# A change to a kernel

A Trainium2 kernel in raw Bass. Each change is traced through the code before it is run; then its result is given, and at the end why.

## The inputs

From the reference program:

~~~python
kernel_name = 'mk_prb_d1_jaxref_r8_3fcf5b'
~~~

The reference program's inputs, by name, type and shape:

~~~text
L0_attn_x: float32 [2, 512, 512]
L0_attn_Wq: float32 [4096, 512]
L0_attn_Wk: float32 [1024, 512]
L0_attn_Wv: float32 [1024, 512]
L0_attn_Wo: float32 [512, 4096]
L0_ffn_router_w: float32 [512, 16]
L0_ffn_router_b: float32 [16]
L0_ffn_router_bias: float32 [16]
L0_ffn_ew1: float32 [16, 512, 128]
L0_ffn_eb1: float32 [16, 128]
L0_ffn_ew2: float32 [16, 512, 128]
L0_ffn_eb2: float32 [16, 128]
L0_ffn_ew3: float32 [16, 128, 512]
L0_ffn_eb3: float32 [16, 512]
L0_ffn_sw1: float32 [512, 256]
L0_ffn_sb1: float32 [256]
L0_ffn_sw2: float32 [512, 256]
L0_ffn_sb2: float32 [256]
L0_ffn_sw3: float32 [256, 512]
L0_ffn_sb3: float32 [512]
~~~

## The kernel

This version passes the check below. Parts that the changes do not touch are left out, as marked.

~~~python
from contextlib import ExitStack
import numpy as np
import concourse.bass as bass
from concourse import mybir
F32 = mybir.dt.float32
F32R = mybir.dt.float32r
BF16 = mybir.dt.bfloat16
ALU = mybir.AluOpType
ACT = mybir.ActivationFunctionType
AX_X = mybir.AxisListType.X
P = 128
B, T, D = 2, 512, 512
TB = T // P
NB = B * TB
HC = D // P
HEADS, KV = 32, 8
G = HEADS // KV
E, GROUPS, TOPG, TOPK = 16, 4, 2, 2
EG = E // GROUPS
SLOTS = E + 2
PAIRS = SLOTS // 2
EPS = 1e-5
BIG = 3.0e38
MASKED = -1.0e38
TR_BANKS, ROUTE_BANK, GATE_BANKS = (5, 6), 7, (4, 5)
LT_BANKS = (3, 4)
UP_BANKS, LIN_BANKS, DOWN_BANKS = (0, 1), (2, 3), (4, 5, 6, 7)
B3_BANKS = UP_BANKS + LIN_BANKS
S_BANKS, PROJ_BANK, OUT_BANK, PT_BANKS, OT_BANK = (0, 1, 2), 3, 4, (5, 6), 7
FIRST_Q_BANKS, FIRST_KV_BANKS, FIRST_KT_BANK = (0, 1, 4, 5), (2, 3), 6
SHARE = [((0, 1), (2, 3)), ((0, 1), (2, 3)), ((0,), (1,), (2,), (3,)), ((0,), (1,), (2,), (3,))]
HALVES = [((0,), (1,)), ((0,), (1,)), ((0, 1), (2, 3)), ((0, 1), (2, 3))]
USES = 12
USE0 = [0, 2, 4, 8]
TRS = 10
TR0 = [0, 1, 3, 6]
Q_SLOT, Q_ORDER = (4, 0, 1, 3), (1, 2, 5, 6)
K_SLOT, K_ORDER, V_SLOT, V_ORDER = 2, 3, 4, 4
def wait_count(eng, sem, value):
    if not isinstance(value, int) or value > 0:
        eng.wait_ge(sem, value)
def count(per_step, g, b, k):
    return (2 * per_step) * g + (per_step * b + k)
def block_before(g, b, i, n=1):
    i -= n
    return (g, b, i) if i >= 0 else (g, 0, i + TB) if b else (g - 1, 1, i + TB)
def build(nc, x, wq, wk, wv, wo, experts, eb3, router_w, router_b, router_bias,
          q_cos, q_sin, k_rot, out):
    gate_rows = nc.dram_tensor("gate_rows", (E, B * T), F32).ap()
    xt = x.rearrange("(n p) d -> n p d", p=P)
    ot = out.rearrange("(n p) d -> n p d", p=P)
    with ExitStack() as ctx:
        def sb(name, shape, dt=F32, stack=ctx):
            return stack.enter_context(nc.sbuf_tensor(name, shape, dt))
        def sem(name):
            return ctx.enter_context(nc.semaphore(name))
        y = sb("y", [P, NB, D])
        xT_hi = sb("xT_hi", [P, HC, B * T], F32R)
        xT_lo = sb("xT_lo", [P, HC, B * T], F32R)
        ident = sb("ident", [P, P])
        ident16 = sb("ident16", [P, P], BF16)
# ... lines 62 to 65 left out
        bank = [ctx.enter_context(nc.psum_tensor(f"bank{i}", [P, 512], F32)) for i in range(8)]
# ... lines 67 to 89 left out
        before = sb("before", [P, E, E], stack=early)
        gates = sb("gates", [P, NB, P], stack=early)
        gT = sb("gT", [P, B * T], stack=early)
# ... lines 93 to 130 left out
        xn_ready, xT_psum, xT_hi_ok, xT_ok = sem("xn_ready"), sem("xT_psum"), sem("xT_hi_ok"), sem("xT_ok")
        lT_psum, lT_copied = sem("lT_psum"), sem("lT_copied")
        rw_ok, logits_ok, shifted_ok, exp_ok = sem("rw_ok"), sem("logits_ok"), sem("shifted_ok"), sem("exp_ok")
        gates_ok, gT_psum, gT_copied, gT_ok = sem("gates_ok"), sem("gT_psum"), sem("gT_copied"), sem("gT_ok")
        gate_stored, b3_psum, b3_added = sem("gate_stored"), sem("b3_psum"), sem("b3_added")
        eraw_in = [sem(f"eraw_in{s}") for s in range(2)]
        gate_in = [sem(f"gate_in{s}") for s in range(2)]
        ones_ok = sem("ones_ok")
        ew_hi_ok, ew_split = sem("ew_hi_ok"), sem("ew_split")
        up_psum, silu_ok, lin_ok, h_ok = sem("up_psum"), sem("silu_ok"), sem("lin_ok"), sem("h_ok")
        h_hi_ok, h_split, down_psum, down_added = sem("h_hi_ok"), sem("h_split"), sem("down_psum"), sem("down_added")
        tables_in = sem("tables_in")
        raw_in = [sem(f"raw_in{s}") for s in range(5)]
# ... lines 144 to 153 left out
        EXPERTS_DONE = NB * PAIRS
        @block.sync
        def _(sp):
            def load(slot, src):
                sp.dma_start(raw[:, slot, :], src).then_inc(raw_in[slot], 16)
            for n in range(NB):
                sp.dma_start(y[:, n, :], xt[n]).then_inc(x_in[n], 16)
            sp.dma_start(rw[:, :, :], router_w.rearrange("(c p) e -> p c e", p=P)).then_inc(small_in, 16)
            sp.dma_start(rb[:, 0, :], router_b.partition_broadcast(P)).then_inc(small_in, 16)
            sp.dma_start(rb[:, 1, :], router_bias.partition_broadcast(P)).then_inc(small_in, 16)
            sp.wait_ge(b3_zero, 1)
            sp.dma_start(b3[0:E + 1, :], eb3).then_inc(small_in, 16)
            for s in range(2):
                sp.dma_start(eraw[:, s, :], experts[s]).then_inc(eraw_in[s], 16)
            for h in range(G):
                load(Q_SLOT[h], wq[h])
            load(K_SLOT, wk[0])
            sp.dma_start(qc[:, :], q_cos).then_inc(tables_in, 16)
            sp.dma_start(qs[:, :], q_sin).then_inc(tables_in, 16)
            sp.dma_start(kr[:, :, :, :], k_rot).then_inc(tables_in, 16)
            sp.wait_ge(gT_copied, 1)
            sp.dma_start(gate_rows, gT[0:E, :]).then_inc(gate_stored, 16)
            sp.wait_ge(gate_stored, 16)
            with sp.Fori(1, PAIRS) as q:
                for s in range(2):
                    sp.wait_ge(ew_split, 6 * q + (s - 1))
                    sp.dma_start(eraw[:, s, :], experts[bass.ds(2 * q + s, 1), :, :].rearrange("a p n -> (a p) n"))\
                      .then_inc(eraw_in[s], 16)
                for s in range(2):
                    sp.wait_ge(lin_ok, 4 * q + (s - 1))
                    sp.dma_start(gate[:, s, :], gate_rows[bass.ds(2 * q + (s - 2), 1), :].partition_broadcast(P)
                                 .rearrange("p a t -> p (a t)")).then_inc(gate_in[s], 16)
            sp.wait_ge(w_split, 1)
            load(V_SLOT, wv[0])
            def key_head(g, more):
                def row(t, n):
                    return t[bass.ds(n, 1), :, :].rearrange("a p n -> (a p) n")
                for c, order in enumerate((Q_ORDER[1], Q_ORDER[2], K_ORDER, Q_ORDER[3])):
                    sp.wait_ge(w_split, 6 * g + order)
                    load(c, row(wo, G * g + c))
                if more:
                    sp.wait_ge(w_split, 6 * g + V_ORDER)
                    load(Q_SLOT[0], row(wq, G * g + G))
                    sp.wait_ge(wo_split, 4 * g + 1)
                    load(Q_SLOT[1], row(wq, G * g + (G + 1)))
                    sp.wait_ge(wo_split, 4 * g + 3)
                    load(Q_SLOT[2], row(wq, G * g + (G + 2)))
                    load(K_SLOT, row(wk, g + 1))
                    sp.wait_ge(wo_split, 4 * g + 4)
                    load(Q_SLOT[3], row(wq, G * g + (G + 3)))
                    sp.wait_ge(w_split, 6 * g + (6 + Q_ORDER[0]))
                    load(V_SLOT, row(wv, g + 1))
            with sp.Fori(0, KV - 1) as g:
                key_head(g, True)
            key_head(KV - 1, False)
            for n in range(NB):
                sp.wait_ge(o_added, 8 * (KV - 1) + n + 1)
                sp.dma_start(ot[n], y[:, n, :]).then_inc(stored, 16)
            sp.wait_ge(stored, 16 * NB)
        @block.gpsimd
        def _(pool):
# ... lines 215 to 227 left out
            def split(hi, lo, src, hi_ok, lo_ok, n):
                nc.gpsimd.tensor_scalar(hi, src, 1.0, 1.0, ALU.mult, ALU.mult).then_inc(hi_ok, 1)
                pool.wait_ge(hi_ok, n)
                nc.gpsimd.tensor_tensor(lo, src, hi.bitcast(F32), ALU.subtract).then_inc(lo_ok, 1)
            def expert_weights(q):
                for s in range(2):
                    pool.wait_ge(eraw_in[s], 16 * q + 16)
                    wait_count(pool, up_psum, 4 * q + (s - 1))
                    wait_count(pool, silu_ok, 4 * q + (s - 1))
                    wait_count(pool, lin_ok, 4 * q + (s - 1))
                    pool.sem_inc(pool_free, 1)
                    nc.gpsimd.tensor_copy(ebias[:, s, :], eraw[:, s, 3 * D:3 * D + 2])
# ... lines 240 to 250 left out
            def add_q(g, b, h):
                pool.wait_ge(q_turned, count(4, g, b, h + 1))
                wait_count(pool, q_split, count(4, g, b, h))
                nc.gpsimd.tensor_tensor(rot[:, 2, :], rot[:, 0, :], rot[:, 1, :], ALU.add).then_inc(q_summed, 1)
            def add_k(g, b, i):
                pool.wait_ge(k_turned, count(2, g, b, i + 1))
                nc.gpsimd.tensor_tensor(ksum[:, 2 * i:2 * i + 2, :], krot[:, 0], krot[:, 1], ALU.add)\
                    .then_inc(k_summed, 1)
            def split_q(g, h, used):
                wait_count(pool, q_psum, used)
                pool.wait_ge(raw_in[Q_SLOT[h]], 32 * g + 16)
                pool.sem_inc(pool_free, 1)
                split(wq_hi[:, h, :], wq_lo[:, h, :], raw[:, Q_SLOT[h], :], w_hi_ok, w_split, 6 * g + Q_ORDER[h])
            def split_kv(g, kv, used):
                slot, order = ((K_SLOT, K_ORDER), (V_SLOT, V_ORDER))[kv]
                wait_count(pool, kv_psum, used)
                pool.wait_ge(raw_in[slot], 32 * g + (16, 32)[kv])
                pool.sem_inc(pool_free, 1)
                src = raw[:, slot, :].rearrange("p (c o) -> p c o", c=HC)
                split(wkv_hi[:, :, kv, :], wkv_lo[:, :, kv, :], src, w_hi_ok, w_split, 6 * g + order)
            def normalise(g, b, i):
                pool.wait_ge(rsum_ok, count(4, g, b, i + 1))
                pool.sem_inc(pool_free, 1)
                for h in range(G):
                    row = prob[:, i % 2, h, 0:P * (i + 1)]
                    last = nc.gpsimd.tensor_scalar(row, row, rsum[:, G * i + h:G * i + h + 1], 1.0, ALU.mult, ALU.mult)
                last.then_inc(prob_ok, 1)
# ... lines 278 to 285 left out
            def step(g, b, more):
                ng, nb = (g, 1) if b == 0 else (g + 1, 0)
                feeds = more or b == 0
                for i in range(TB):
                    if feeds and i:
                        add_q(ng, nb, i - 1)
                    normalise(g, b, i)
                    if feeds and i < 2:
                        add_k(ng, nb, i)
                    if feeds and i == TB - 1:
                        add_q(ng, nb, i)
                    if more:
# ... lines 298 to 304 left out
                            split_q(g + 1, 2, count(4, g, 1, 3))
                        if (b, i) == (1, 0):
                            split_q(g + 1, 3, count(4, g, 1, 4))
            with pool.Fori(0, KV - 1) as g:
                step(g, 0, True)
                step(g, 1, True)
            step(KV - 1, 0, False)
            step(KV - 1, 1, False)
        @block.scalar
        def _(act):
            act.wait_ge(var_ready, 1)
            nc.scalar.activation(lnt[:, 1, :], lnt[:, 0, :], ACT.Sqrt).then_inc(std_ready, 1)
            for n in range(B * HC):
                c, b = n % HC, n // HC
                act.wait_ge(xT_psum, n + 1)
                nc.scalar.activation(xT_hi[:, c, b * T:(b + 1) * T], bank[TR_BANKS[n % 2]][:, :], ACT.Copy)\
                    .then_inc(xT_hi_ok, 1)
            act.wait_ge(lT_psum, 1)
            for j in range(B):
                last = nc.scalar.activation(lT[:, j * T:(j + 1) * T], bank[LT_BANKS[j]][0:E, :], ACT.Copy)
            last.then_inc(lT_copied, 1)
            act.wait_ge(shifted_ok, 1)
            nc.scalar.activation(score, score, ACT.Exp).then_inc(exp_ok, 1)
            def gates_in_rows():
                act.wait_ge(gT_psum, 1)
                for j in range(2):
                    last = nc.scalar.activation(gT[:, j * T:(j + 1) * T], bank[GATE_BANKS[j]][:, :], ACT.Copy)
                last.then_inc(gT_copied, 1)
            def pair(q):
                for t in range(4):
                    s, b = t % 2, t // 2
                    act.wait_ge(up_psum, 4 * q + (t + 1))
                    wait_count(act, h_ok, 4 * q + (t - 1))
                    nc.scalar.activation(act_out[:, t % 2, :], bank[UP_BANKS[t % 2]][:, :], ACT.Silu,
                                         bias=ebias[:, s, 0:1]).then_inc(silu_ok, 1)
                    act.wait_ge(h_ok, 4 * q + (t + 1))
                    nc.scalar.activation(h_hi[:, s, b, :], hid[:, t % 2, :], ACT.Copy).then_inc(h_hi_ok, 1)
            pair(0)
            gates_in_rows()
            with act.Fori(1, PAIRS) as q:
                pair(q)
            def hi_q(g, b, h):
                act.wait_ge(q_summed, count(4, g, b, h + 1))
                nc.scalar.activation(q_hi[:, b, h, :], rot[:, 2, :], ACT.Copy).then_inc(q_hi_ok, 1)
            def hi_v(g, b, i, at=PROJ_BANK):
                act.wait_ge(k_turned, count(2, g, b, i + 1))
                if i == 0:
                    wait_count(act, pv_done, count(TRS, g, b, TR0[TB - 1] + 2 - 2 * TRS))
                src = bank[at].rearrange("p (n k o) -> p n k o", n=2, k=2)[:, :, 1, :]
                nc.scalar.activation(v_hi[:, b, 2 * i:2 * i + 2, :], src, ACT.Copy).then_inc(v_hi_ok, 1)
            def hi_kT(g, b, at=PROJ_BANK):
                act.wait_ge(kT_psum, count(1, g, b, 1))
                nc.scalar.activation(kT_hi[:, b, :], bank[at][:, :], ACT.Copy).then_inc(kT_hi_ok, 1)
            def exps(g, b, i, m):
                use = USE0[i] + m
                act.wait_ge(max_ok, count(USES, g, b, use + 1))
                for k, h in enumerate(SHARE[i][m]):
                    col = slice(G * i + h, G * i + h + 1)
                    last = nc.scalar.activation(prob[:, i % 2, h, 0:P * (i + 1)],
                                                bank[S_BANKS[use % 3]][:, 256 * k:256 * k + P * (i + 1)], ACT.Exp,
                                                bias=nmax[:, col], accum_out=psum_row[:, col])
                last.then_inc(exps_ok, 1)
            def hi_oT(pg, pb, pi):
                act.wait_ge(pv_done, count(TRS, pg, pb, TR0[pi] + pi + 1))
                wait_count(act, o_psum, count(4 * G, pg, pb, G * (pi - 1)))
                nc.scalar.activation(oT_hi[:, pi % 2], bank[OT_BANK].rearrange("p (h t) -> p h t", h=G), ACT.Copy)\
                    .then_inc(oT_hi_ok, 1)
            def hi_pT(g, b, n):
                act.wait_ge(pT_psum, count(TRS, g, b, n + 1))
                wait_count(act, pv_done, count(TRS, g, b, n - 1))
                nc.scalar.activation(pT_hi[:, n % 2, :], bank[PT_BANKS[n % 2]][:, :], ACT.Copy).then_inc(pT_hi_ok, 1)
            hi_v(0, 0, 0, FIRST_KV_BANKS[0])
            hi_v(0, 0, 1, FIRST_KV_BANKS[1])
# ... lines 378 to 382 left out
            def hi_wo(g, c):
                if not isinstance(g, int) or g > 0:
                    act.wait_ge(o_psum, 32 * g + (c - 3))
                act.wait_ge(raw_in[c], 32 * g + 32)
                nc.scalar.activation(wo_hi[:, c, :], raw[:, c, :], ACT.Copy).then_inc(wo_hi_ok, 1)
            def slot(g, b, i, more, begun):
                following = (g, 1) if b == 0 else (g + 1, 0)
# ... lines 390 to 434 left out
            def key_head(g, more, first=False):
                for n in range(B * TB):
                    slot(g, n // TB, n % TB, more, n > 0 or not first)
# ... lines 438 to 441 left out
            for j in range(TB):
                hi_pT(KV - 1, 1, TR0[TB - 1] + j)
            hi_oT(KV - 1, 1, TB - 1)
        @block.vector
        def _(dve):
            done = [0]
            def link(ins):
                done[0] += 1
                ins.then_inc(chain, 1)
                dve.wait_ge(chain, done[0])
# ... lines 452 to 461 left out
            var, std, inv, tmp = (lnt[:, k, :] for k in range(4))
            nc.vector.tensor_scalar(var, mv[:, :, 1], EPS, None, ALU.add).then_inc(var_ready, 1)
            dve.wait_ge(std_ready, 1)
            link(nc.vector.reciprocal(inv, std))
            link(nc.vector.tensor_tensor(tmp, inv, inv, ALU.mult))
            link(nc.vector.tensor_tensor(tmp, tmp, var, ALU.mult))
            link(nc.vector.tensor_scalar(tmp, tmp, -0.5, 1.5, ALU.mult, ALU.add))
            link(nc.vector.tensor_tensor(inv, inv, tmp, ALU.mult))
            for n in range(NB):
                nc.vector.tensor_scalar(xn[:, n, :], y[:, n, :], mv[:, n, 0:1], inv[:, n:n + 1],
                                        ALU.subtract, ALU.mult).then_inc(xn_ready, 1)
            dve.wait_ge(small_in, 64)
            link(nc.vector.tensor_copy(rw_hi[:, :, :], rw[:, :, :]))
            nc.vector.tensor_tensor(rw_lo[:, :, :], rw[:, :, :], rw_hi[:, :, :].bitcast(F32), ALU.subtract)\
                .then_inc(rw_ok, 1)
            link(nc.vector.tensor_copy(b3_hi[:, :], b3[:, :]))
            link(nc.vector.tensor_tensor(b3_lo[:, :], b3[:, :], b3_hi[:, :].bitcast(F32), ALU.subtract))
            for n in range(B * HC):
                c, b = n % HC, n // HC
                span = slice(b * T, (b + 1) * T)
                dve.wait_ge(xT_hi_ok, n + 1)
                nc.vector.tensor_tensor(xT_lo[:, c, span], bank[TR_BANKS[n % 2]][:, :], xT_hi[:, c, span].bitcast(F32),
                                        ALU.subtract).then_inc(xT_ok, 1)
            def hidden(q, t):
                s, b = t % 2, t // 2
                h = hid[:, t % 2, :]
                dve.wait_ge(up_psum, 4 * q + (t + 1))
                if b == 0:
                    if isinstance(q, int):
                        dve.wait_ge(ones_ok, 1)
                    else:
                        dve.wait_ge(gate_in[s], 16 * q)
                nc.vector.scalar_tensor_tensor(h, bank[LIN_BANKS[t % 2]][:, :], ebias[:, s, 1:2],
                                               gate[:, s, b * T:(b + 1) * T], ALU.add, ALU.mult).then_inc(lin_ok, 1)
                dve.wait_ge(lin_ok, 4 * q + (t + 1))
                dve.wait_ge(silu_ok, 4 * q + (t + 1))
                nc.vector.tensor_tensor(h, h, act_out[:, t % 2, :], ALU.mult).then_inc(h_ok, 1)
                dve.wait_ge(h_hi_ok, 4 * q + (t + 1))
                nc.vector.tensor_tensor(h_lo[:, s, b, :], h, h_hi[:, s, b, :].bitcast(F32), ALU.subtract)\
                    .then_inc(h_split, 1)
            def over_blocks(row):
                return row.unsqueeze(1).broadcast_to([P, NB, E])
            def over_experts(col):
                return col.unsqueeze(2).broadcast_to([P, NB, E])
            dve.wait_ge(logits_ok, 1)
            logits = bank[ROUTE_BANK][:, 0:NB * E].rearrange("p (n e) -> p n e", n=NB)
            link(nc.vector.tensor_tensor(score, logits, over_blocks(rb[:, 0, :]), ALU.add))
            link(nc.vector.tensor_reduce(red[:, 0, :], score, AX_X, ALU.max))
            nc.vector.tensor_tensor(score, score, over_experts(red[:, 0, :]), ALU.subtract).then_inc(shifted_ok, 1)
            dve.wait_ge(exp_ok, 1)
            link(nc.vector.tensor_reduce(red[:, 1, :], score, AX_X, ALU.add))
            link(nc.vector.reciprocal(red[:, 2, :], red[:, 1, :]))
            link(nc.vector.tensor_tensor(score, score, over_experts(red[:, 2, :]), ALU.mult))
            link(nc.vector.tensor_tensor(score, score, over_blocks(rb[:, 1, :]), ALU.add))
            def top(result, v, n, k, between=lambda t: None):
                v_i = v.unsqueeze(3).broadcast_to([P, NB, n, n])
                v_j = v.unsqueeze(2).broadcast_to([P, NB, n, n])
                more, same = beat[:, 0, :, 0:n, 0:n], beat[:, 1, :, 0:n, 0:n]
                link(nc.vector.tensor_tensor(more, v_j, v_i, ALU.is_gt))
                link(nc.vector.tensor_tensor(same, v_j, v_i, ALU.is_equal))
                between(1)
                link(nc.vector.tensor_tensor(same, same, before[:, 0:n, 0:n].unsqueeze(1).broadcast_to([P, NB, n, n]),
                                             ALU.mult))
                link(nc.vector.tensor_tensor(more, more, same, ALU.add))
                between(2)
                link(nc.vector.tensor_reduce(result, more, AX_X, ALU.add))
                link(nc.vector.tensor_scalar(result, result, float(k), None, ALU.is_lt))
            dve.wait_ge(consts, 8)
            in_groups = score.rearrange("p n (g e) -> p n g e", g=GROUPS)
            link(nc.vector.tensor_reduce(grp[:, 0], in_groups, AX_X, ALU.max))
            top(grp[:, 1], grp[:, 0], GROUPS, TOPG)
            link(nc.vector.tensor_scalar(grp[:, 2], grp[:, 1], -1.0, BIG, ALU.add, ALU.mult))
            masked_groups = masked.rearrange("p n (g e) -> p n g e", g=GROUPS)
            link(nc.vector.tensor_tensor(masked_groups, in_groups,
                                         grp[:, 1].unsqueeze(3).broadcast_to([P, NB, GROUPS, EG]), ALU.mult))
            link(nc.vector.tensor_tensor(masked_groups, masked_groups,
                                         grp[:, 2].unsqueeze(3).broadcast_to([P, NB, GROUPS, EG]), ALU.add))
            hidden(0, 0)
            top(chosen, masked, E, TOPK, between=lambda t: hidden(0, t))
            nc.vector.tensor_tensor(gates[:, :, 0:E], score, chosen, ALU.mult).then_inc(gates_ok, 1)
            def add_down(q, b):
                for k in range(TB):
                    n = TB * b + k
                    dve.wait_ge(down_psum, 8 * q + (n + 1))
                    nc.vector.tensor_tensor(y[:, n, :], y[:, n, :], bank[DOWN_BANKS[n % 4]][:, :], ALU.add)\
                        .then_inc(down_added, 1)
            hidden(0, 3)
            dve.wait_ge(gT_copied, 1)
            link(nc.vector.tensor_copy(gT_hi[:, :], gT[:, :]))
            nc.vector.tensor_tensor(gT_lo[:, :], gT[:, :], gT_hi[:, :].bitcast(F32), ALU.subtract).then_inc(gT_ok, 1)
            add_down(0, 0)
            dve.wait_ge(down_added, TB)
            for n in range(NB):
                dve.wait_ge(b3_psum, n + 1)
                nc.vector.tensor_tensor(y[:, n, :], y[:, n, :], bank[B3_BANKS[n % 4]][:, :], ALU.add)\
                    .then_inc(b3_added, 1)
            with dve.Fori(1, PAIRS) as q:
                hidden(q, 0)
                hidden(q, 1)
                add_down(q - 1, 1)
                hidden(q, 2)
                hidden(q, 3)
                add_down(q, 0)
            add_down(PAIRS - 1, 1)
            dve.wait_ge(tables_in, 48)
            def turn_q1(g, b, h, at=PROJ_BANK):
                dve.wait_ge(q_psum, count(4, g, b, h + 1))
                wait_count(dve, q_summed, count(4, g, b, h))
                nc.vector.tensor_tensor(rot[:, 0, :], bank[at][:, :], qc[:, :], ALU.mult)
            def turn_q2(g, b, h, at=PROJ_BANK):
                q = bank[at]
                nc.vector.tensor_tensor(rot[0:64, 1, :], q[64:128, :], qs[64:128, :], ALU.mult)
                nc.vector.tensor_tensor(rot[64:128, 1, :], q[0:64, :], qs[0:64, :], ALU.mult).then_inc(q_turned, 1)
            def lo_q(g, b, h):
                dve.wait_ge(q_hi_ok, count(4, g, b, h + 1))
                nc.vector.tensor_tensor(q_lo[:, b, h, :], rot[:, 2, :], q_hi[:, b, h, :].bitcast(F32), ALU.subtract)\
                    .then_inc(q_split, 1)
            def turn_k(g, b, i, at=PROJ_BANK):
                k = bank[at].rearrange("p (n k f o) -> p n k f o", n=2, k=2, f=2)[:, :, 0]
                table = kr[:, 2 * i:2 * i + 2]
                one, two = (krot[:, m].rearrange("p n (f o) -> p n f o", f=2) for m in range(2))
                dve.wait_ge(kv_psum, count(2, g, b, i + 1))
                wait_count(dve, k_summed, count(2, g, b, i))
                nc.vector.tensor_tensor(one, k, table[:, :, 0:1, :].broadcast_to([P, 2, 2, 64]), ALU.mult)
                nc.vector.tensor_tensor(two[:, :, 0, :], k[:, :, 1, :], table[:, :, 1, :], ALU.mult)
                nc.vector.tensor_tensor(two[:, :, 1, :], k[:, :, 0, :], table[:, :, 2, :], ALU.mult)\
                    .then_inc(k_turned, 1)
            def lo_v(g, b, i, at=PROJ_BANK):
                src = bank[at].rearrange("p (n k o) -> p n k o", n=2, k=2)[:, :, 1, :]
                dve.wait_ge(v_hi_ok, count(2, g, b, i + 1))
                nc.vector.tensor_tensor(v_lo[:, b, 2 * i:2 * i + 2, :], src, v_hi[:, b, 2 * i:2 * i + 2, :].bitcast(F32),
                                        ALU.subtract).then_inc(v_split, 1)
            def lo_kT(g, b, at=PROJ_BANK):
                dve.wait_ge(kT_hi_ok, count(1, g, b, 1))
                nc.vector.tensor_tensor(kT_lo[:, b, :], bank[at][:, :], kT_hi[:, b, :].bitcast(F32),
                                        ALU.subtract).then_inc(kT_split, 1)
            def maxima(g, b, i, m):
                heads = SHARE[i][m]
                use, k = USE0[i] + m, len(heads)
                s = bank[S_BANKS[use % 3]][:, :].rearrange("p (k s) -> p k s", k=k)[:, :, 0:P * (i + 1)]
                dve.wait_ge(s_psum, count(USES, g, b, use + 1))
                col = G * i + heads[0]
                nc.vector.tensor_reduce(nmax[:, col:col + k], s, AX_X, ALU.max, negate=True).then_inc(max_ok, 1)
            def inverse_sums(g, b, i):
                dve.wait_ge(exps_ok, count(USES, g, b, USE0[i] + len(SHARE[i])))
                nc.vector.reciprocal(rsum[:, G * i:G * i + G], psum_row[:, G * i:G * i + G]).then_inc(rsum_ok, 1)
            def lo_oT(pg, pb, pi):
                dve.wait_ge(oT_hi_ok, count(4, pg, pb, pi + 1))
                nc.vector.tensor_tensor(oT_lo[:, pi % 2], bank[OT_BANK].rearrange("p (h t) -> p h t", h=G),
                                        oT_hi[:, pi % 2].bitcast(F32), ALU.subtract).then_inc(oT_split, 1)
            def add_out(pg, pb, pi):
                dve.wait_ge(o_psum, count(4 * G, pg, pb, G * (pi + 1)))
                n = TB * pb + pi
                nc.vector.tensor_tensor(y[:, n, :], y[:, n, :], bank[OUT_BANK][:, :], ALU.add).then_inc(o_added, 1)
            def lo_pT(g, b, n):
                dve.wait_ge(pT_hi_ok, count(TRS, g, b, n + 1))
                nc.vector.tensor_tensor(pT_lo[:, n % 2, :], bank[PT_BANKS[n % 2]][:, :],
                                        pT_hi[:, n % 2, :].bitcast(F32), ALU.subtract).then_inc(pT_split, 1)
# ... lines 620 to 623 left out
            for h in range(G):
# ... lines 625 to 631 left out
                wait_count(dve, q_split, h)
                nc.vector.tensor_tensor(rot[:, 2, :], rot[:, 0, :], rot[:, 1, :], ALU.add).then_inc(q_summed, 1)
            lo_q(0, 0, TB - 1)
            def lo_wo(g, c):
                dve.wait_ge(wo_hi_ok, 4 * g + (c + 1))
                nc.vector.tensor_tensor(wo_lo[:, c, :], raw[:, c, :], wo_hi[:, c, :].bitcast(F32),
                                        ALU.subtract).then_inc(wo_split, 1)
            def slot(g, b, i, more, begun, begun2):
                following = (g, 1) if b == 0 else (g + 1, 0)
                feeds = more or b == 0
# ... lines 642 to 678 left out
                if i >= 2:
# ... lines 680 to 689 left out
                    maxima(g, b, i, 3)
                    if feeds and i == 2:
                        lo_kT(*following)
                    inverse_sums(g, b, i)
                    if feeds:
                        lo_q(*following, i - 1)
                if feeds and i == 3:
                    turn_q1(*following, 3)
                    turn_q2(*following, 3)
                if begun:
                    lo_oT(*last)
                if b == 0 and i == 1:
                    lo_wo(g, 2)
                    lo_wo(g, 3)
                if begun2:
                    add_out(*block_before(g, b, i, 2))
            def key_head(g, more, first=False):
                for n in range(B * TB):
                    slot(g, n // TB, n % TB, more, n > 0 or not first, n > 1 or not first)
            key_head(0, True, first=True)
            with dve.Fori(1, KV - 1) as g:
                key_head(g, True)
            key_head(KV - 1, False)
            for j in range(TB):
                lo_pT(KV - 1, 1, TR0[TB - 1] + j)
            add_out(KV - 1, 1, TB - 2)
            lo_oT(KV - 1, 1, TB - 1)
            add_out(KV - 1, 1, TB - 1)
        @block.tensor
        def _(pe):
            def product(dst, terms, stop=True):
                for k, (a_hi, a_lo, c_hi, c_lo) in enumerate(terms):
                    nc.tensor.matmul(dst, a_lo, c_hi, start=k == 0, stop=False)
                    nc.tensor.matmul(dst, a_hi, c_lo, start=False, stop=False)
                    last = nc.tensor.matmul(dst, a_hi, c_hi, start=False, stop=stop and k == len(terms) - 1)
                return last
            pe.wait_ge(consts, 8)
            for n in range(B * HC):
                c, b = n % HC, n // HC
                pe.wait_ge(xn_ready, TB * (b + 1))
                wait_count(pe, xT_ok, n - 1)
                for k in range(TB):
                    last = nc.tensor.transpose(bank[TR_BANKS[n % 2]][:, k * P:(k + 1) * P],
                                               xn[:, TB * b + k, c * P:(c + 1) * P], ident[:, :])
                last.then_inc(xT_psum, 1)
            pe.wait_ge(rw_ok, 1)
            pe.wait_ge(xT_ok, B * HC)
            for b in range(B):
                span = slice(b * T, (b + 1) * T)
                last = product(bank[LT_BANKS[b]][0:E, :],
                               [(rw_hi[:, c, :], rw_lo[:, c, :], xT_hi[:, c, span], xT_lo[:, c, span])
                                for c in range(HC)])
            last.then_inc(lT_psum, 1)
            def logits_by_token():
                pe.wait_ge(lT_copied, 1)
                for n in range(NB):
                    last = nc.tensor.transpose(bank[ROUTE_BANK][:, n * E:(n + 1) * E], lT[:, n * P:(n + 1) * P],
                                               ident[0:E, 0:E])
                last.then_inc(logits_ok, 1)
            def gates_in_rows():
                pe.wait_ge(gates_ok, 1)
                for n in range(NB):
                    last = nc.tensor.transpose(bank[GATE_BANKS[n // TB]][:, n % TB * P:(n % TB + 1) * P],
                                               gates[:, n, :], ident[:, :])
                last.then_inc(gT_psum, 1)
            def output_biases():
                pe.wait_ge(gT_ok, 1)
                pe.wait_ge(silu_ok, 4)
                pe.wait_ge(lin_ok, 4)
                for n in range(NB):
                    cols = slice(n * P, (n + 1) * P)
                    wait_count(pe, b3_added, n - 3)
                    product(bank[B3_BANKS[n % 4]][:, :],
                            [(gT_hi[:, cols], gT_lo[:, cols], b3_hi[:, :], b3_lo[:, :])]).then_inc(b3_psum, 1)
            def up(q, t):
                s, b = t % 2, t // 2
                span = slice(b * T, (b + 1) * T)
                if b == 0:
                    pe.wait_ge(ew_split, 6 * q + (2 + 2 * s))
                wait_count(pe, silu_ok, 4 * q + (t - 1))
                wait_count(pe, lin_ok, 4 * q + (t - 1))
                for m, banks in enumerate((UP_BANKS, LIN_BANKS)):
                    last = product(bank[banks[t % 2]][:, :],
                                   [(ew_hi[:, s, m, c * P:(c + 1) * P], ew_lo[:, s, m, c * P:(c + 1) * P],
                                     xT_hi[:, c, span], xT_lo[:, c, span]) for c in range(HC)])
                last.then_inc(up_psum, 1)
            def down(q, b):
                pe.wait_ge(h_split, 4 * q + (2 * b + 2))
                if b == 0:
                    pe.wait_ge(ew_split, 6 * q + 6)
                for k in range(TB):
                    n = TB * b + k
                    wait_count(pe, down_added, 8 * q + (n - 3))
                    cols = slice(k * P, (k + 1) * P)
                    product(bank[DOWN_BANKS[n % 4]][:, :],
                            [(h_hi[:, s, b, cols], h_lo[:, s, b, cols], ew_hi[:, s, 2, :], ew_lo[:, s, 2, :])
                             for s in range(2)]).then_inc(down_psum, 1)
            up(0, 0)
            logits_by_token()
            pe.wait_ge(lT_copied, 1)
            up(0, 1)
            up(0, 2)
            up(0, 3)
            gates_in_rows()
            pe.wait_ge(gT_copied, 1)
            down(0, 0)
            output_biases()
            pe.wait_ge(b3_added, NB)
            with pe.Fori(1, PAIRS) as q:
                up(q, 0)
                up(q, 1)
                down(q - 1, 1)
                up(q, 2)
                up(q, 3)
                down(q, 0)
            down(PAIRS - 1, 1)
            def project_q(g, b, h, c, weights, at=None):
                span = slice(b * T, (b + 1) * T)
                if c == 0 and weights:
                    pe.wait_ge(w_split, 6 * g + Q_ORDER[h])
                if c == 0 and at is None:
                    if h < 2:
                        pe.wait_ge(v_split, count(2, g, b, h + 1))
                    elif h == 2:
                        pe.wait_ge(kT_split, count(1, g, b, 1))
                    else:
                        pe.wait_ge(q_turned, count(4, g, b, 3))
                q, col = bank[PROJ_BANK if at is None else at][:, :], slice(c * P, (c + 1) * P)
                nc.tensor.matmul(q, wq_lo[:, h, col], xT_hi[:, c, span], start=c == 0, stop=False)
                nc.tensor.matmul(q, wq_hi[:, h, col], xT_lo[:, c, span], start=False, stop=False)
                last = nc.tensor.matmul(q, wq_hi[:, h, col], xT_hi[:, c, span], start=False, stop=c == HC - 1)
                if c == HC - 1:
                    last.then_inc(q_psum, 1)
            def project_kv(g, b, i, k, weights, at=None):
                if weights and k == 0:
                    pe.wait_ge(w_split, 6 * g + V_ORDER)
                if at is None and k == 0:
                    pe.wait_ge(q_turned, count(4, g, b, i))
                n = TB * b + 2 * i + k
                cols = slice(n * P, (n + 1) * P)
                last = product(bank[PROJ_BANK if at is None else at][:, k * 2 * P:(k + 1) * 2 * P],
                               [(xT_hi[:, c, cols], xT_lo[:, c, cols],
                                 wkv_hi[:, c].rearrange("p k o -> p (k o)"),
                                 wkv_lo[:, c].rearrange("p k o -> p (k o)")) for c in range(HC)])
                if k == 1:
                    last.then_inc(kv_psum, 1)
            def transpose_k(g, b, at=None):
                if at is None:
                    pe.wait_ge(q_turned, count(4, g, b, 2))
                pe.wait_ge(k_summed, count(2, g, b, 2))
                for k in range(TB):
                    last = nc.tensor.transpose(bank[PROJ_BANK if at is None else at][:, k * P:(k + 1) * P], ksum[:, k, :], ident[:, :])
                last.then_inc(kT_psum, 1)
            def scores(g, b, i, half):
# ... lines 844 to 848 left out
                for m in HALVES[i][half]:
                    use = USE0[i] + m
                    wait_count(pe, exps_ok, count(USES, g, b, use - 2))
                    for k, h in enumerate(SHARE[i][m]):
# ... lines 853 to 856 left out
                        diagonal = 256 * k + P * i
                        last = nc.tensor.matmul(s[:, diagonal:diagonal + P], ident16[:, :], causal[:, :],
                                                start=False, stop=True)
                    last.then_inc(s_psum, 1)
            def transpose_p(g, b, i, j):
                n = TR0[i] + j
                if j == 0:
                    pe.wait_ge(prob_ok, count(4, g, b, i + 1))
                wait_count(pe, pT_split, count(TRS, g, b, n - 1))
                for h in range(G):
                    last = nc.tensor.transpose(bank[PT_BANKS[n % 2]][:, h * P:(h + 1) * P],
                                               prob[:, i % 2, h, j * P:(j + 1) * P], ident[:, :])
                last.then_inc(pT_psum, 1)
            def values(g, b, i, j):
                n = TR0[i] + j
                pe.wait_ge(pT_split, count(TRS, g, b, n + 1))
                if j == 0:
                    wait_count(pe, oT_split, count(4, g, b, i))
                a_hi, a_lo, c_hi, c_lo = v_hi[:, b, j, :], v_lo[:, b, j, :], pT_hi[:, n % 2, :], pT_lo[:, n % 2, :]
                nc.tensor.matmul(bank[OT_BANK][:, :], a_lo, c_hi, start=j == 0, stop=False)
                nc.tensor.matmul(bank[OT_BANK][:, :], a_hi, c_lo, start=False, stop=False)
                nc.tensor.matmul(bank[OT_BANK][:, :], a_hi, c_hi, start=False, stop=j == i).then_inc(pv_done, 1)
            def project_out(pg, pb, pi, h, wo_of=None):
                if wo_of is not None:
                    pe.wait_ge(wo_split, 4 * wo_of + (h + 1))
                if h == 0:
                    pe.wait_ge(oT_split, count(4, pg, pb, pi + 1))
                    wait_count(pe, o_added, count(4, pg, pb, pi))
                dst, k = bank[OUT_BANK][:, :], pi % 2
                nc.tensor.matmul(dst, oT_lo[:, k, h], wo_hi[:, h, :], start=h == 0, stop=False)
                nc.tensor.matmul(dst, oT_hi[:, k, h], wo_lo[:, h, :], start=False, stop=False)
                last = nc.tensor.matmul(dst, oT_hi[:, k, h], wo_hi[:, h, :], start=False, stop=h == G - 1)
                last.then_inc(o_psum, 1)
            pe.wait_ge(silu_ok, 4 * PAIRS)
            pe.wait_ge(lin_ok, 4 * PAIRS)
            project_kv(0, 0, 0, 0, True, FIRST_KV_BANKS[0])
            project_kv(0, 0, 0, 1, True, FIRST_KV_BANKS[0])
            for h in range(G):
                if h == 0:
                    project_kv(0, 0, 1, 0, True, FIRST_KV_BANKS[1])
                    project_kv(0, 0, 1, 1, True, FIRST_KV_BANKS[1])
                if h == 2:
                    pe.wait_ge(down_added, EXPERTS_DONE)
                    transpose_k(0, 0, FIRST_KT_BANK)
                for c in range(HC):
                    project_q(0, 0, h, c, True, FIRST_Q_BANKS[h])
            def slot(g, b, i, more, begun, begun2):
                ng, nb = (g, 1) if b == 0 else (g + 1, 0)
                last, last2 = block_before(g, b, i), block_before(g, b, i, 2)
                steps_q, steps_kv, steps_out = [], [], []
                if more or b == 0:
                    steps_q = [lambda c=c: project_q(ng, nb, i, c, b == 1) for c in range(HC)]
                    if i < 2:
                        steps_kv = [lambda k=k: project_kv(ng, nb, i, k, b == 1, None if begun else PROJ_BANK)
                                    for k in range(2)]
                    elif i == 2:
                        steps_kv = [lambda: transpose_k(ng, nb)]
                if begun2:
                    wo_of = g if b == 0 and i == 2 else None
                    steps_out = [lambda h=h: project_out(*last2, h, wo_of) for h in range(G)]
                out, kv, q = steps_out, steps_kv, steps_q
                if i == 0 and not begun:
                    ahead, between, rest = kv, [], q
                elif i == 0:
                    ahead, between = out[:2], [[], kv[:1], kv[1:], out[2:3]]
                    rest = out[3:] + q
                elif i == 1:
                    ahead, between, rest = [], [out[:2] + kv], out[2:] + q
                elif i == 2:
                    ahead, between, rest = [], [out[:2], kv], out[2:] + q
                else:
                    ahead, between, rest = [], [out[:1], q[:1], q[1:]], out[1:]
                n = last[2] + 1 if begun else 0
                scores(g, b, i, 0)
                for j in range(min(2, n)):
                    transpose_p(*last, j)
                for work in ahead:
                    work()
                scores(g, b, i, 1)
                for j in range(len(between)):
                    for work in between[j]:
                        work()
                    if j < n:
                        values(*last, j)
                    if j + 2 < n:
                        transpose_p(*last, j + 2)
                for work in rest:
                    work()
            def key_head(g, more, first=False):
                for n in range(B * TB):
                    slot(g, n // TB, n % TB, more, n > 0 or not first, n > 1 or not first)
            key_head(0, True, first=True)
            with pe.Fori(1, KV - 1) as g:
                key_head(g, True)
            key_head(KV - 1, False)
            last = (KV - 1, 1, TB - 1)
            transpose_p(*last, 0)
            transpose_p(*last, 1)
            for j in range(TB):
                project_out(KV - 1, 1, TB - 2, j)
                values(*last, j)
                if j + 2 < TB:
                    transpose_p(*last, j + 2)
            for h in range(G):
                project_out(*last, h)
def rotary_tables():
    half = P // 2
    inv = 1.0 / 500000.0 ** (np.arange(0, P, 2, dtype=np.float32) / P)
    wavelen = 2.0 * np.pi / inv
    scaled = np.where(wavelen > 1024.0, inv / 8.0, inv)
    smooth = (1024.0 / wavelen - 1.0) / (4.0 - 1.0)
    smoothed = (1.0 - smooth) / 8.0 * inv + smooth * inv
    medium = (wavelen <= 1024.0) & (wavelen >= 256.0)
    freq = np.where(medium, smoothed, scaled).astype(np.float32)
    angle = np.arange(T, dtype=np.float32)[:, None] * freq[None, :]
    cos, sin = np.cos(angle), np.sin(angle)
    scale = np.float32(1.0 / np.sqrt(P))
    q_cos = np.concatenate([cos.T, cos.T]) * scale
    q_sin = np.concatenate([sin.T, -sin.T]) * scale
    k_rot = np.stack([cos, -sin, sin], axis=1).reshape(TB, P, 3, half).transpose(1, 0, 2, 3)
    return [np.ascontiguousarray(a, dtype=np.float32) for a in (q_cos, q_sin, k_rot)]
def kernel(L0_attn_x, L0_attn_Wq, L0_attn_Wk, L0_attn_Wv, L0_attn_Wo, L0_ffn_router_w, L0_ffn_router_b,
           L0_ffn_router_bias, L0_ffn_ew1, L0_ffn_eb1, L0_ffn_ew2, L0_ffn_eb2, L0_ffn_ew3, L0_ffn_eb3,
           L0_ffn_sw1, L0_ffn_sb1, L0_ffn_sw2, L0_ffn_sb2, L0_ffn_sw3, L0_ffn_sb3):
    import concourse.bacc as bacc
    from concourse.bass_utils import run_bass_kernel_spmd
    def heads(w, n):
        return np.asarray(w).reshape(n, P, HC, P).transpose(0, 3, 2, 1).reshape(n, P, D)
    def halves(w):
        w = np.asarray(w)
        return np.moveaxis(w.reshape(*w.shape[:-1], 2, P), -2, 0)
    def rows(w1):
        return w1.reshape(SLOTS, HC, P, P).transpose(0, 2, 1, 3).reshape(SLOTS, P, D)
# ... lines 990 to 1012 left out
    args = [nc.dram_tensor(k, a.shape, mybir.dt.from_np(a.dtype), kind="ExternalInput").ap()
            for k, a in arrays.items()]
    result = nc.dram_tensor("result", (B * T, D), F32, kind="ExternalOutput").ap()
# ... lines 1016 to 1019 left out
~~~

## The check

Each version is built for the chip and then run in the instruction-level simulator with its race detector on. The run must end, and the outputs must be finite and agree with the reference within bounds. A version can fail by a data race, a semaphore race, a deadlock, NaN or inf, wrong values, a read of memory that it has not written, or a refusal by the build. The simulator fills memory that was never written with NaN and refuses most reads of bytes that still belong to an earlier tile.

## Change 1, to the kernel above

~~~diff
--- before.py
+++ after.py
@@ -22,7 +22,7 @@
 EPS = 1e-5
 BIG = 3.0e38
 MASKED = -1.0e38
-TR_BANKS, ROUTE_BANK, GATE_BANKS = (5, 6), 7, (4, 5)
+TR_BANKS, ROUTE_BANK, GATE_BANKS = (5, 6, 0, 1), 7, (1, 3)
 LT_BANKS = (3, 4)
 UP_BANKS, LIN_BANKS, DOWN_BANKS = (0, 1), (2, 3), (4, 5, 6, 7)
 B3_BANKS = UP_BANKS + LIN_BANKS
@@ -171,18 +171,24 @@
             sp.dma_start(qc[:, :], q_cos).then_inc(tables_in, 16)
             sp.dma_start(qs[:, :], q_sin).then_inc(tables_in, 16)
             sp.dma_start(kr[:, :, :, :], k_rot).then_inc(tables_in, 16)
-            sp.wait_ge(gT_copied, 1)
-            sp.dma_start(gate_rows, gT[0:E, :]).then_inc(gate_stored, 16)
-            sp.wait_ge(gate_stored, 16)
-            with sp.Fori(1, PAIRS) as q:
+            def weights(q):
                 for s in range(2):
                     sp.wait_ge(ew_split, 6 * q + (s - 1))
                     sp.dma_start(eraw[:, s, :], experts[bass.ds(2 * q + s, 1), :, :].rearrange("a p n -> (a p) n"))\
                       .then_inc(eraw_in[s], 16)
+            def gate_pair(q):
                 for s in range(2):
                     sp.wait_ge(lin_ok, 4 * q + (s - 1))
                     sp.dma_start(gate[:, s, :], gate_rows[bass.ds(2 * q + (s - 2), 1), :].partition_broadcast(P)
                                  .rearrange("p a t -> p (a t)")).then_inc(gate_in[s], 16)
+            weights(1)
+            sp.wait_ge(gT_copied, 1)
+            sp.dma_start(gate_rows, gT[0:E, :]).then_inc(gate_stored, 16)
+            sp.wait_ge(gate_stored, 16)
+            with sp.Fori(1, PAIRS - 1) as q:
+                gate_pair(q)
+                weights(q + 1)
+            gate_pair(PAIRS - 1)
             sp.wait_ge(w_split, 1)
             load(V_SLOT, wv[0])
             def key_head(g, more):
@@ -317,7 +323,7 @@
             for n in range(B * HC):
                 c, b = n % HC, n // HC
                 act.wait_ge(xT_psum, n + 1)
-                nc.scalar.activation(xT_hi[:, c, b * T:(b + 1) * T], bank[TR_BANKS[n % 2]][:, :], ACT.Copy)\
+                nc.scalar.activation(xT_hi[:, c, b * T:(b + 1) * T], bank[TR_BANKS[n % 4]][:, :], ACT.Copy)\
                     .then_inc(xT_hi_ok, 1)
             act.wait_ge(lT_psum, 1)
             for j in range(B):
@@ -480,7 +486,7 @@
                 c, b = n % HC, n // HC
                 span = slice(b * T, (b + 1) * T)
                 dve.wait_ge(xT_hi_ok, n + 1)
-                nc.vector.tensor_tensor(xT_lo[:, c, span], bank[TR_BANKS[n % 2]][:, :], xT_hi[:, c, span].bitcast(F32),
+                nc.vector.tensor_tensor(xT_lo[:, c, span], bank[TR_BANKS[n % 4]][:, :], xT_hi[:, c, span].bitcast(F32),
                                         ALU.subtract).then_inc(xT_ok, 1)
             def hidden(q, t):
                 s, b = t % 2, t // 2
@@ -550,11 +556,6 @@
             link(nc.vector.tensor_copy(gT_hi[:, :], gT[:, :]))
             nc.vector.tensor_tensor(gT_lo[:, :], gT[:, :], gT_hi[:, :].bitcast(F32), ALU.subtract).then_inc(gT_ok, 1)
             add_down(0, 0)
-            dve.wait_ge(down_added, TB)
-            for n in range(NB):
-                dve.wait_ge(b3_psum, n + 1)
-                nc.vector.tensor_tensor(y[:, n, :], y[:, n, :], bank[B3_BANKS[n % 4]][:, :], ALU.add)\
-                    .then_inc(b3_added, 1)
             with dve.Fori(1, PAIRS) as q:
                 hidden(q, 0)
                 hidden(q, 1)
@@ -562,6 +563,12 @@
                 hidden(q, 2)
                 hidden(q, 3)
                 add_down(q, 0)
+            dve.wait_ge(down_added, EXPERTS_DONE - TB)
+            for n in range(NB):
+                dve.wait_ge(b3_psum, n + 1)
+                nc.vector.tensor_tensor(y[:, n, :], y[:, n, :], bank[B3_BANKS[n % 4]][:, :], ALU.add)\
+                    .then_inc(b3_added, 1)
+            dve.wait_ge(b3_added, NB)
             add_down(PAIRS - 1, 1)
             dve.wait_ge(tables_in, 48)
             def turn_q1(g, b, h, at=PROJ_BANK):
@@ -727,9 +734,9 @@
             for n in range(B * HC):
                 c, b = n % HC, n // HC
                 pe.wait_ge(xn_ready, TB * (b + 1))
-                wait_count(pe, xT_ok, n - 1)
+                wait_count(pe, xT_ok, n - 3)
                 for k in range(TB):
-                    last = nc.tensor.transpose(bank[TR_BANKS[n % 2]][:, k * P:(k + 1) * P],
+                    last = nc.tensor.transpose(bank[TR_BANKS[n % 4]][:, k * P:(k + 1) * P],
                                                xn[:, TB * b + k, c * P:(c + 1) * P], ident[:, :])
                 last.then_inc(xT_psum, 1)
             pe.wait_ge(rw_ok, 1)
@@ -748,14 +755,16 @@
                 last.then_inc(logits_ok, 1)
             def gates_in_rows():
                 pe.wait_ge(gates_ok, 1)
+                pe.wait_ge(silu_ok, 4)
+                pe.wait_ge(lin_ok, 4)
                 for n in range(NB):
                     last = nc.tensor.transpose(bank[GATE_BANKS[n // TB]][:, n % TB * P:(n % TB + 1) * P],
                                                gates[:, n, :], ident[:, :])
                 last.then_inc(gT_psum, 1)
             def output_biases():
                 pe.wait_ge(gT_ok, 1)
-                pe.wait_ge(silu_ok, 4)
-                pe.wait_ge(lin_ok, 4)
+                pe.wait_ge(silu_ok, 4 * PAIRS)
+                pe.wait_ge(lin_ok, 4 * PAIRS)
                 for n in range(NB):
                     cols = slice(n * P, (n + 1) * P)
                     wait_count(pe, b3_added, n - 3)
@@ -790,18 +799,17 @@
             up(0, 1)
             up(0, 2)
             up(0, 3)
+            down(0, 0)
             gates_in_rows()
-            pe.wait_ge(gT_copied, 1)
-            down(0, 0)
-            output_biases()
-            pe.wait_ge(b3_added, NB)
             with pe.Fori(1, PAIRS) as q:
                 up(q, 0)
+                pe.wait_ge(gT_copied, 1)
                 up(q, 1)
                 down(q - 1, 1)
                 up(q, 2)
                 up(q, 3)
                 down(q, 0)
+            output_biases()
             down(PAIRS - 1, 1)
             def project_q(g, b, h, c, weights, at=None):
                 span = slice(b * T, (b + 1) * T)
@@ -887,8 +895,7 @@
                 nc.tensor.matmul(dst, oT_hi[:, k, h], wo_lo[:, h, :], start=False, stop=False)
                 last = nc.tensor.matmul(dst, oT_hi[:, k, h], wo_hi[:, h, :], start=False, stop=h == G - 1)
                 last.then_inc(o_psum, 1)
-            pe.wait_ge(silu_ok, 4 * PAIRS)
-            pe.wait_ge(lin_ok, 4 * PAIRS)
+            pe.wait_ge(b3_added, NB)
             project_kv(0, 0, 0, 0, True, FIRST_KV_BANKS[0])
             project_kv(0, 0, 0, 1, True, FIRST_KV_BANKS[0])
             for h in range(G):
@@ -950,13 +957,16 @@
                 key_head(g, True)
             key_head(KV - 1, False)
             last = (KV - 1, 1, TB - 1)
+            project_out(KV - 1, 1, TB - 2, 0)
+            project_out(KV - 1, 1, TB - 2, 1)
             transpose_p(*last, 0)
             transpose_p(*last, 1)
+            project_out(KV - 1, 1, TB - 2, 2)
             for j in range(TB):
-                project_out(KV - 1, 1, TB - 2, j)
                 values(*last, j)
                 if j + 2 < TB:
                     transpose_p(*last, j + 2)
+            project_out(KV - 1, 1, TB - 2, 3)
             for h in range(G):
                 project_out(*last, h)
 def rotary_tables():
~~~

### Trace

1. Hunks, in order.
- `TR_BANKS` becomes (5, 6, 0, 1) and `GATE_BANKS` becomes (1, 3).
- sync: `weights(1)` goes ahead of the gate store. The loop runs `gate_pair(q)` then `weights(q + 1)` for q = 1..7, with `gate_pair(8)` after it. It touches eraw, gate, gate_rows, ew_split, lin_ok, eraw_in and gate_in.
- scalar, vector, tensor: `n % 4` indexes TR_BANKS, and PE waits `xT_ok` at n - 3.
- vector: the b3 additions move from before the expert loop to after it, with waits `down_added` 68 and `b3_added` 8.
- tensor: `gates_in_rows` gains silu_ok/lin_ok 4 and `output_biases` waits for 36 of each. `down(0, 0)` precedes `gates_in_rows`, `gT_copied` is awaited inside the loop, and `output_biases` follows the loop.
- tensor: `b3_added` 8 replaces silu_ok/lin_ok 36 before attention.
- tensor tail: `project_out` of block (7,1,2) is spread differently. It touches banks 4, 5, 6, 7.

2. Transposes of x. Trips n = 0..3 use banks 5, 6, 0, 1 with no positive wait. At n = 4, PE waits xT_ok 1, so DVE has read bank 5 of trip 0, and DVE itself had waited `xT_hi_ok` 1, so ACT had read it too. At n = 7 the wait is 4, for trip 3 in bank 1. Could `up(0, 0)` overwrite bank 0 while trip 6 is still being read? PE executes `pe.wait_ge(xT_ok, B * HC)` before the lT products, so all eight reads are over. All three engines use the same modulo. Bank 3 of LT is first rewritten by `up(0, 1)`, after `lT_copied`.

3. sync order. The old sequence after the store was weights 1, gates 1, weights 2, gates 2, and so on to 8. The new one is weights 1, store, gates 1, weights 2, ..., weights 8, gates 8. Only the store has moved. `weights(1)` waits ew_split 5 and 6, both given by Pool's pair 0. PE's `up(0, 1)` needs 4 and `down(0, 0)` needs 6 from that same pair 0, and the printed waits of `expert_weights(0)` are counts at or below zero plus `eraw_in` 16. Part of that function is left out, but its printed calls are unchanged.
A middle trip, q = 4: `gate_pair` waits lin_ok 15 and 16 and loads rows 6 and 7. `weights(5)` waits ew_split 29 and 30 and loads experts 10 and 11. Last: `gate_pair(8)` waits lin_ok 31 and 32 and loads rows 14 and 15; `weights(8)` loads 16 and 17 of 18 slots. Integer arguments to `bass.ds` already occur in `key_head(KV - 1, False)`.
Each eraw reload follows the split that consumed the previous load, so one DMA per slot semaphore is in flight. The store still precedes the first gate read through `gate_stored` 16.

4. `down(0, 0)` before the gates. It writes banks 4, 5, 6, 7, with down_added waits of -3..0, all skipped. Bank 4 was LT, and PE has passed `lT_copied` 1. Banks 5 and 6 are closed by xT_ok 8. Bank 7 holds the logits: is DVE's read of them over? `down` waits h_split 2. DVE reaches `hidden(0, 0)` only after the logits read, which is in `link` and so waited on chain. That orders it without gates_ok. Four products need no addition to happen first, so PE passes on.

5. Gate transposes in banks 1 and 3. `up(0, 3)` last wrote these banks. The new waits silu_ok 4 and lin_ok 4 cover ACT's read of bank 1 and DVE's read of bank 3. Can they stall? DVE issues gates_ok, then `hidden(0, 3)`, whose lin_ok is the fourth; only afterwards does it wait for gT_copied. ACT's fourth Silu waits h_ok 2, met inside `top`. ACT then finishes pair 0 and waits gT_psum, which PE now supplies. No cycle.

6. First loop trip on PE. `up(1, 0)` writes banks 0 and 2 after silu_ok 3 and lin_ok 3, while ACT may be copying banks 1 and 3: disjoint. `pe.wait_ge(gT_copied, 1)` then precedes `up(1, 1)`, which writes 1 and 3. Later trips meet the same value at once.
Does `up(1, 0)` starve? It needs ew_split 8, hence `weights(1)`, which is now earlier. `hidden(1, 0)` needs gate_in[0] 16, hence the store, hence gT_copied, which ACT gives without waiting on trip 1.
`down(0, 1)` waits down_added 1..4. DVE gives those in `add_down(0, 0)`, after gT_copied.

7. Overwriting h. The removed `b3_added` wait on PE used to stand between pairs 0 and 1. Now trip 1 writes h_hi/h_lo for b = 0 after up_psum 5, and PE issues `up(1, 0)` after `down(0, 0)`. The Trainium skill (TensorE) says MATMULs complete in program order, so the operands have been read. For b = 1, `up(1, 2)` follows `down(0, 1)` in the same way.

8. y additions on DVE. The Trainium skill (VectorE) warns that same-engine read-after-write needs a wait. Inside the loop, `add_down(q, ·)` for block n waits down_psum 8q+n+1, and PE issued that product after down_added 8q+n-3, which exceeds 8(q-1)+n+1. At the end, NB * PAIRS = 72, so `EXPERTS_DONE - TB` is 68: exactly the additions through `add_down(8, 0)`. The b3 additions for n = 0..7 therefore read settled y. `b3_added` 8 then guards y[4..7] for `add_down(8, 1)`.

9. `output_biases` at the end. silu_ok 36 and lin_ok 36 free banks 0..3. Trips n = 4..7 wait b3_added 1..4, matching n % 4. DVE reaches those additions after down_psum 68, already issued, and PE's `down(8, 1)` waits down_added 65..68, all given before b3. Neither engine waits for the other's later work.
`project_kv` then uses banks 2 and 3, and `project_q` banks 0 and 1, after b3_added 8. That closes DVE's reads, and the 36-counts were already waited by PE. Banks 4, 5 and 6 still stand behind `down_added` 72.

10. Lifetime of gT_hi, gT_lo, b3_hi, b3_lo. They are now read late, and gates and gT sit in `stack=early`. Could attention storage over the same bytes be written first? The allocations and Pool's start-up lines are left out. DVE's attention writes follow b3_psum 8; ACT's `hi_v` follows k_turned; ksum and prob follow those. The candidates include Pool's first weight splits into wq/wkv, which run near the end of the experts. Whether these share bytes with the gT pieces is not printed, so nothing visible fails here, but the uncertainty remains.

11. Tail. `project_out(7,1,2,0)` waits oT_split of block 2 and o_added of block 1; DVE does both in slot (7,1,3). Transposes go to banks 5 and 6, values to 7, and the split accumulation stays in 4. `values` j = 0 waits oT_split of block 2, already met. ACT's last `hi_oT` writes oT_hi[1], while block 2's projection reads oT_hi[0]. Product 3 precedes the final `project_out(*last, 0)`, so DVE's `add_out(7,1,2)` gets its o_psum, then `lo_oT`, then the final projection. No loop of waits.

12. Weighing. Every printed bank, count and order closes. The riskiest new access is the gate transpose into banks 1 and 3, closed by silu_ok/lin_ok 4 before it and `pe.wait_ge(gT_copied, 1)` before `up(q, 1)`. The residual doubt is a possible race over hidden storage overlap. The forecast is that it passes.

Verdict before the run: it passes the check (chance of passing: 77 in 100).

### Result

The version passed the check.

## Why change 1 passed

A near version failed with a data race:

~~~text
PsumBankConflict: PSUM bank conflict (core 0): PE WRITE(bank1) and the earlier Activation READ(bank1) both use PSUM bank 1, partitions 0-31, and nothing orders them: the earlier instruction is Activation instruction #21 and engine PE is only synchronized with Activation instructions through #19.
Prior Instruction I-694 : ACT Activation wait:S[gT_psum]>=1 out=[dt.float32@gT_set:[[1024, 128], [1, 512]]] in=[dt.float32@bank1_set:[[512, 128], [1, 512]], 0, 1, 0] func=ActivationFunctionType.Copy 
[cut]
~~~

From that version to this one:

~~~diff
--- before.py
+++ after.py
@@ -804,4 +804,5 @@
             with pe.Fori(1, PAIRS) as q:
                 up(q, 0)
+                pe.wait_ge(gT_copied, 1)
                 up(q, 1)
                 down(q - 1, 1)
@@ -927,6 +928,4 @@
                     ahead, between = out[:2], [[], kv[:1], kv[1:], out[2:3]]
                     rest = out[3:] + q
-                elif i == 1 and not begun2:
-                    ahead, between, rest = [], [[]], kv + q
                 elif i == 1:
                     ahead, between, rest = [], [out[:2] + kv], out[2:] + q
@@ -959,11 +958,14 @@
             key_head(KV - 1, False)
             last = (KV - 1, 1, TB - 1)
+            project_out(KV - 1, 1, TB - 2, 0)
+            project_out(KV - 1, 1, TB - 2, 1)
             transpose_p(*last, 0)
             transpose_p(*last, 1)
+            project_out(KV - 1, 1, TB - 2, 2)
             for j in range(TB):
-                project_out(KV - 1, 1, TB - 2, j)
                 values(*last, j)
                 if j + 2 < TB:
                     transpose_p(*last, j + 2)
+            project_out(KV - 1, 1, TB - 2, 3)
             for h in range(G):
                 project_out(*last, h)
~~~

The weak place is the gate transposes' new home. `GATE_BANKS` is now (1, 3), and those are also the second bank of `UP_BANKS` and of `LIN_BANKS`. PE no longer waits for the copies straight after `gates_in_rows()`; it goes into the expert loop, where `up(q, 0)` writes banks 0 and 2 and `up(q, 1)` writes banks 1 and 3. In the first trip `up(1, 1)` waits `ew_split` 10, `silu_ok` 4 and `lin_ok` 4. The last two are counted before ACT's gate copies, and no printed wait behind `ew_split` 10 is on `gT_copied`, so nothing printed covers them.

The added `pe.wait_ge(gT_copied, 1)` between the two calls does. Both copies are on ACT, whose queue is strict FIFO by the PSUM page, and the increment sits on the second.

The near version lacks that line. Its message names a PE write to bank 1 against the ACT copy that waited `gT_psum` and reads `bank1_set`, with PE synchronized only through ACT #19 while the copy is #21. The PE instruction is cut from the message; `up(1, 1)` is the likely writer. The PSUM page supplies the rule: two engines on one bank and quadrant must be kept apart by a semaphore. In the original kernel, `pe.wait_ge(gT_copied, 1)` right after `gates_in_rows()` protected the same copies, then in banks 4 and 5.

The trace in hindsight. The forecast was right. Steps 5 and 6 decided it: silu_ok 4 and lin_ok 4 before the transposes, then `gT_copied` 1 before `up(1, 1)`. Recounted: `EXPERTS_DONE - TB` is 72 - 4 = 68, `weights(1)` waits 5 and 6, `gate_pair(8)` waits 31 and 32, `output_biases` waits 36 of each. Step 10 rested on left-out allocations and left open a storage overlap of the gT and b3 pieces; step 3 rested on the partly left-out `expert_weights`. The pass settles both for the simulator. A chip was not run.

To carry over. When a PSUM result moves into banks that a later loop reuses, and the wait for its evacuation is postponed, check that the wait stands before the first write to those same banks in the first trip, since older counters may stop short of the new copies.
